# A change to a kernel

A Trainium2 kernel in raw Bass. Each change is traced through the code before it is run; then its result is given, and at the end why.

## The inputs

The reference program's inputs, by name, type and shape:

~~~text
x: float32 [32, 64, 256]
ctx_1024: float32 [32, 64, 128]
fside_BxSx2_0: float32 [32, 64, 2]
L0_xattn_Wq: float32 [256, 256]
L0_xattn_Wkv: float32 [128, 512]
L0_xattn_Wout: float32 [256, 256]
L0_xattn_bout: float32 [256]
L0_ffn_W1: float32 [1024, 256]
L0_ffn_b1: float32 [1024]
L0_ffn_W2: float32 [256, 1024]
L0_ffn_b2: float32 [256]
L0_ffn_s_act1: float32 [1]
L0_ffn_s_act2: float32 [1]
~~~

## The kernel

This version passes the check below. Parts that the changes do not touch are left out, as marked.

~~~python
import numpy as np
BATCH, SEQ, DIM, CTX = 32, 64, 256, 128
HEADS = 32
HD = DIM // HEADS
FFN = 1024
TOK = BATCH * SEQ
P = 128
TILES = TOK // P
GROUPS = 4
HG = HEADS // GROUPS
WIDE = 512
WT = WIDE // P
NWIDE = TOK // WIDE
CHUNK = 256
NCHUNK = TOK // CHUNK
KD = DIM // P
FT = FFN // P
HP = HEADS // 2
VC = HD + 1
AVN = 2 * 2 * VC
def _build(nc, t):
    import concourse.bass as bass
    from concourse import mybir
    f32, f16, bf16 = mybir.dt.float32, mybir.dt.float16, mybir.dt.bfloat16
    ALU = mybir.AluOpType
    ACT = mybir.ActivationFunctionType
    AX = mybir.AxisListType
    ReduceOp = bass.bass_isa.ReduceOp
    EPS = 1e-5
    ROUND = 1.5 * 2.0 ** 23
    SMIN, SMAX = -8.0, 7.0
    UMAX = 15.0
    QOFF = 128.0
    I32 = 2.0 ** 31
    FREQ = (1.0, float(np.float32(10000.0) ** np.float32(-0.5)))
    TWO_PI_HI = 6.28125
    TWO_PI_LO = float(2 * np.pi - 6.28125)
    PI_IN = 3.1415925
    SM_SCALE = float(1.0 / np.sqrt(HD).astype(np.float32))
    def sb(name, shape, dt=f32):
        return nc.alloc_sbuf_tensor(name, shape, dt)
    def sem(name):
        return nc.alloc_semaphore(name)
# ... lines 44 to 64 left out
    w1f = trig_or_ffn[:, 0:4 * WIDE]
    w2f = sb("w2f", [P, 4 * WIDE])
# ... lines 67 to 69 left out
    boutp = sb("boutp", [1, 3, DIM], bf16)
    bout_rows = sb("bout_rows", [3, DIM], bf16)
# ... lines 72 to 110 left out
    on = trigT_or_o[:, 0:DIM].rearrange("p (s h d) -> p s h d", h=HP, s=2)
    oT = trigT_or_o[:, DIM:2 * DIM].rearrange("p (e s q) -> p e s q", s=2, e=2)
    rs = sb("rs", [P, TILES])
    rnd = sb("rnd", [P, 2])
# ... lines 115 to 123 left out
    SW, ISW, C12, IC12, IS12, UA = (sc[:, 2 * i:2 * i + 2] for i in range(6))
# ... lines 125 to 128 left out
    r2 = proj_w_or_b[0:1, DIM:2 * DIM]
    r2p = proj_w_or_b[0:1, 512:896].bitcast(bf16).rearrange("p (i n) -> p i n", i=3)
    r2rows = proj_w_or_b[0:3, 896:1024].bitcast(bf16)
    ones3 = sb("ones3", [3, P], bf16)
    qk_scr = nc.dram_tensor("qk_scr", [2 * GROUPS, HG, 16, TOK], f16).ap()
    ksw_scr = nc.dram_tensor("ksw_scr", [GROUPS, P, TOK], f16).ap()
    ps = nc.alloc_psum_tensor("ps", [P, 8, 512], f32)
# ... lines 136 to 143 left out
        sem(n) for n in ("trig_arg", "trig_ok", "trigT_ps", "trigT_sb", "tab_ps", "tab_sb"))
# ... lines 145 to 147 left out
        sem(n) for n in ("var_ok", "rstd_ok", "nmr_ok", "xln_ok", "xT_ps", "xT_sb"))
# ... lines 149 to 151 left out
    lo_ok = [sem("qlo_ok"), sem("klo_ok")]
    scr_ok = [sem(f"scr{n}_ok") for n in range(NWIDE)]
    zeros_ok = sem("zeros_ok")
    ld_max = [sem("ld_max0"), sem("ld_max1")]
    ld_main = [sem("ld_main0"), sem("ld_main1")]
    s_ps, s_red = sem("s_ps"), sem("s_red")
    m_ps, m_sb, m_row = sem("m_ps"), sem("m_sb"), sem("m_row")
    st_ps, exp_ok, phi_ok, plo_ok = sem("st_ps"), sem("exp_ok"), sem("phi_ok"), sem("plo_ok")
    vm_ok = sem("vm_ok")
    av_ps, on_ok, rd_ok = sem("av_ps"), sem("on_ok"), sem("rd_ok")
    ot_ps, ot_sb = sem("ot_ps"), sem("ot_sb")
    wo_ps, x1_ok = sem("wo_ps"), sem("x1_ok")
    bout_ok, ld_bout, ld_rows = sem("bout_ok"), sem("ld_bout"), sem("ld_rows")
    wm_ok, wma_ok, isw_ok, wr_ok, wu_ok, wq_ok, bu_ok = (
        sem(n) for n in ("wm_ok", "wma_ok", "isw_ok", "wr_ok", "wu_ok", "wq_ok", "bu_ok"))
    ld_w2, st_ok = sem("ld_w2"), sem("st_ok")
    r2_ps, r2_read, r2_ok, r2_ld = sem("r2_ps"), sem("r2_read"), sem("r2_ok"), sem("r2_ld")
    var2_ok, rstd2_ok, xq_ok, xqT_ps, xqT_sb = (
        sem(n) for n in ("var2_ok", "rstd2_ok", "xq_ok", "xqT_ps", "xqT_sb"))
    h_ps, h_sb, h_ok, y_ps, y_ok = (sem(n) for n in ("h_ps", "h_sb", "h_ok", "y_ps", "y_ok"))
    out_ok = [sem("out0_ok"), sem("out1_ok")]
    x_tiles = t["x"].rearrange("(n p) d -> p n d", p=P)
    out_tiles = t["out"].rearrange("(n p) d -> p n d", p=P)
    ds = bass.ds
    LD_MISC = 16 * 5
    STORES = 16 * 4
    MAX_LOADS, MAIN_LOADS = 16 * (HG + 1), 16 * (HG + 2)
    TAIL = TILES // 4
    ZERO_PARTS = 4
    TABLE_BANKS = (0, 1, 2, 3)
    PARTS2 = ((0, TILES - WT), (TILES - WT, TILES))
    def lagged(it, j, lag):
        if j >= lag:
            return None if isinstance(it, int) and it == TAIL else (it, j - lag)
        return None if isinstance(it, int) and it == 0 else (it - 1, j - lag + 4)
    with nc.Block() as block:
        @block.sync
        def _(sp):
# ... lines 190 to 192 left out
            sp.dma_start(wk[:, :], t["wk"]).then_inc(ld_wk, 16)
            sp.dma_start(x_sb[:, WT:TILES, :], x_tiles[:, WT:TILES, :]).then_inc(ld_x, 16)
            sp.dma_start(wq[:, :, :], t["wq"].rearrange("(k p) n -> p k n", p=P)).then_inc(ld_wq, 16)
            sp.dma_start(ctxT[:, WIDE:TOK], t["ctxT"][:, WIDE:TOK]).then_inc(ld_ctx, 16)
# ... lines 197 to 205 left out
            def store_scratch(n):
                tok = slice(n * WIDE, (n + 1) * WIDE)
                for w in (1, 0):
                    sp.wait_ge(hi_ok[w], n + 1)
                    sp.wait_ge(lo_ok[w], n + 1)
                    sp.dma_start(qk_scr[w * GROUPS:(w + 1) * GROUPS].rearrange("g h (i x) t -> (g h i) x t", x=4)[:, :, tok],
                                 hl[n][w].rearrange("p e a t -> p (e a) t")).then_inc(scr_ok[n], 16)
                    if w:
                        for a in range(2):
                            sp.dma_start(ksw_scr.rearrange("g (r e a) t -> (g r) e a t", e=2, a=2)[:, :, 1 - a, tok],
                                         hl[n][1][:, :, a, :]).then_inc(scr_ok[n], 16)
            q_scr, k_scr = qk_scr[0:GROUPS], qk_scr[GROUPS:]
            def load_max_operands(tok0, b):
                tk = ds(tok0, CHUNK)
                for h in range(HG):
                    sp.dma_start(qk[16 * h:16 * h + 16, b, GROUPS:, h, :],
                                 k_scr[:, h].rearrange("g r t -> r g t")[:, :, tk]).then_inc(ld_max[b], 16)
                sp.dma_start(qst[:, b, :, :], q_scr.rearrange("g h r t -> (h r) g t")[:, :, tk]
                             ).then_inc(ld_max[b], 16)
            def load_main_operands(tok0, b):
                tk = ds(tok0, CHUNK)
                for h in range(HG):
                    sp.dma_start(qk[16 * h:16 * h + 16, b, 0:GROUPS, h, :],
                                 q_scr[:, h].rearrange("g r t -> r g t")[:, :, tk]).then_inc(ld_main[b], 16)
                sp.dma_start(kst[:, b, :, :], k_scr.rearrange("g h r t -> (h r) g t")[:, :, tk]
                             ).then_inc(ld_main[b], 16)
                sp.dma_start(ksw[:, b, :, :], ksw_scr.rearrange("g r t -> r g t")[:, :, tk]
                             ).then_inc(ld_main[b], 16)
# ... lines 234 to 236 left out
            sp.wait_ge(zeros_ok, 3)
            load_max_operands(0, 0)
            sp.wait_ge(scr_ok[1], STORES)
            load_main_operands(0, 0)
            store_scratch(2)
            sp.wait_ge(prod_half, 4 * NWIDE)
            sp.dma_start(w1f.rearrange("p (k n) -> p k n", k=KD),
                         t["w1"].rearrange("(k p) n -> p k n", p=P)).then_inc(ld_wf, 16)
            store_scratch(3)
            sp.wait_ge(bout_ok, 3)
            for i in range(3):
                sp.dma_start(bout_rows[i:i + 1, :], boutp[0:1, i, :]).then_inc(ld_rows, 16)
            def max_row(it, j):
                sp.wait_ge(m_sb, 4 * it + j + 1)
                sp.dma_start(mgrp[0:P:32, j % 2, :, :], mrow[:, j % 2, :]).then_inc(m_row, 16)
            def loads(it, last):
                max_row(it, 0)
                if isinstance(it, int) and it == 0:
                    sp.wait_ge(zeros_ok, 3 + ZERO_PARTS)
                    load_max_operands(CHUNK, 1)
                load_main_operands(it * 4 * P + CHUNK, 1)
                max_row(it, 1)
                if not last:
                    load_max_operands(it * 4 * P + 2 * CHUNK, 0)
                max_row(it, 2)
                if not last:
                    load_main_operands(it * 4 * P + 2 * CHUNK, 0)
                max_row(it, 3)
                if not last:
                    load_max_operands(it * 4 * P + 3 * CHUNK, 1)
            loads(0, False)
            sp.wait_ge(scr_ok[2], STORES)
# ... lines 269 to 271 left out
            loads(NCHUNK // 2 - 1, True)
            sp.wait_ge(r2_ok, 3)
            for i in range(3):
                sp.dma_start(r2rows[i:i + 1, :], r2p[0:1, i, :]).then_inc(r2_ld, 16)
            for n in range(NWIDE):
                for b in range(2):
                    sp.wait_ge(y_ok, 2 * n + b + 1)
# ... lines 279 to 281 left out
            for o in out_ok:
                sp.wait_ge(o, 16 * NWIDE)
        @block.gpsimd
        def _(pool):
            pool.memset(mhalf[:, :], -0.5).then_inc(consts_ok, 1)
            pool.memset(neg128[:, :], -QOFF).then_inc(consts_ok, 1)
            pool.memset(ones3[:, :], 1.0).then_inc(consts_ok, 1)
            pool.memset(rnd[:, 0:1], ROUND).then_inc(consts_ok, 1)
            pool.memset(rnd[:, 1:2], -ROUND).then_inc(consts_ok, 1)
            pool.memset(ones[:, :], 1.0).then_inc(zeros_ok, 1)
            pool.memset(qk[:, 0, 0:GROUPS, :, :].bitcast(f32), 0.0).then_inc(zeros_ok, 1)
            def rstd1(part, first, last):
                pool.wait_ge(var_ok, part + 1)
                nc.gpsimd.tensor_tensor(rstd[:, first:last], ve[:, first:last], mhalf[:, first:last],
                                        ALU.pow).then_inc(rstd_ok, 1)
            def max_of_weights(i, count):
                pool.wait_ge(wm_ok, count)
                pool.wait_ge(rstd_ok, 2)
                nc.gpsimd.partition_all_reduce(wmaxa[:, i:i + 1], wmax[:, i:i + 1], P, ReduceOp.absmax
                                               ).then_inc(wma_ok, 1)
                pool.wait_ge(wma_ok, count)
            def clear_part(i):
                size = 2 * GROUPS // ZERO_PARTS
                pool.memset(qk[:, 1, i * size:(i + 1) * size, :, :].bitcast(f32), 0.0).then_inc(zeros_ok, 1)
            def rotate(n):
                for o, w in enumerate((1, 0)):
                    for h, op in enumerate((ALU.subtract, ALU.add)):
                        pool.wait_ge(prod_half, 4 * n + 2 * o + h + 1)
                        nc.gpsimd.tensor_tensor(rot[w][:, h * WIDE:(h + 1) * WIDE], prod[:, 2 * h, :],
                                                prod[:, 2 * h + 1, :], op).then_inc(rot_half, 1)
                if n < 2:
                    clear_part(ZERO_PARTS - 2 + n)
                if n == NWIDE - 1:
                    pool.wait_ge(xT_ps, KD * NWIDE)
                    pool.memset(xln_or_v[:, :], 0.0).then_inc(dch2, 1)
                pool.wait_ge(hi_ok[0], n + 1)
                nc.gpsimd.tensor_tensor(hl[n][0][:, :, 1, :], rot[0].rearrange("p (e t) -> p e t", e=2),
                                        hl[n][0][:, :, 0, :], ALU.subtract).then_inc(lo_ok[0], 1)
            pool.wait_ge(consts_ok, 5)
            rstd1(0, 0, WT)
            pool.memset(qk[:, 0, GROUPS:, :, :].bitcast(f32), 0.0).then_inc(zeros_ok, 1)
            for i in range(ZERO_PARTS - 2):
                clear_part(i)
            rstd1(1, WT, TILES)
            for n in range(NWIDE):
                rotate(n)
            pool.wait_ge(dch2, 1)
            pool.wait_ge(lo_ok[0], NWIDE)
            for b in range(2):
                v = vmov[64 * b:64 * b + 64, :, 0, :].rearrange("p u (h s e c) -> p u h s e c", s=2, e=2, c=VC)
                for u in range(2):
                    pool.memset(v[:, u, :, b, :, HD], 1.0).then_inc(dch2, 1)
            pool.wait_ge(dch2, 5)
            max_of_weights(1, 1)
            def low_part(it, ph):
                for g in range(GROUPS):
                    pool.wait_ge(phi_ok, GROUPS * (4 * it + ph) + g + 1)
                    cols = slice(512 * g, 512 * g + 512)
                    nc.gpsimd.tensor_tensor(p_lo[:, ph % 2, cols], p32[:, g, :], p_hi[:, ph % 2, cols],
                                            ALU.subtract).then_inc(plo_ok, 1)
            low_part(0, 0)
            low_part(0, 1)
            pool.wait_ge(plo_ok, 2 * GROUPS)
            max_of_weights(0, 2)
            low_part(0, 2)
            with pool.Fori(1, TAIL) as it:
                for j in range(4):
                    low_part(*lagged(it, j, 1))
            def rstd2(part):
                first, last = PARTS2[part]
                pool.wait_ge(var2_ok, part + 1)
                nc.gpsimd.tensor_tensor(rstd[:, first:last], ve[:, first:last], mhalf[:, first:last],
                                        ALU.pow).then_inc(rstd2_ok, 1)
            rstd2(0)
            low_part(TAIL - 1, 3)
            rstd2(1)
        @block.scalar
        def _(act):
            act.dma_start(ident[:, :], t["ident"]).then_inc(ld_id, 16)
            act.dma_start(sel[:, :], t["sel"]).then_inc(ld_id, 16)
            act.dma_start(wv[:, :], t["wv"]).then_inc(ld_wv, 16)
            act.wait_ge(consts_ok, 5)
            act.wait_ge(trig_arg, 1)
            nc.scalar.activation(trig[:, :], y8[:, :], ACT.Sin).then_inc(trig_ok, 1)
            def v_high(r):
                act.wait_ge(v_ps, r + 1)
                nc.scalar.activation(v_hi[:, r * WT:(r + 1) * WT, :].rearrange("p n d -> p (n d)"),
                                     ps[:, 6:8, :].rearrange("p b n -> p (b n)"), ACT.Copy).then_inc(vhi_ok, 1)
            def xT_copy(n):
                for k in range(KD):
                    act.wait_ge(xT_ps, KD * n + k + 1)
                    nc.scalar.activation(xT[:, k, ds(n * WIDE, WIDE)], ps[:, k, :], ACT.Copy).then_inc(xT_sb, 1)
            def norm1(n):
                if isinstance(n, int) and n < 2:
                    act.wait_ge(nmr_ok, n + 1)
                if not (isinstance(n, int) and n == 0):
                    act.wait_ge(xT_ps, KD * n)
                for i in range(WT):
                    ins = nc.scalar.activation(
                        xln[:, i, :], x_sb[:, ds(n * WT + i, 1), :].rearrange("p o d -> p (o d)"), ACT.Identity,
                        scale=rstd[:, ds(n * WT + i, 1)], bias=nmr[:, ds(n * WT + i, 1)])
                ins.then_inc(xln_ok, 1)
            def high_part(n, w):
                act.wait_ge(rot_half, 4 * n + 4 - 2 * w)
                if n == NWIDE - 1:
                    act.wait_ge(scr_ok[0], STORES)
                nc.scalar.activation(hl[n][w][:, :, 0, :], rot[w].rearrange("p (e t) -> p e t", e=2),
                                     ACT.Copy).then_inc(hi_ok[w], 1)
            norm1(0)
            xT_copy(0)
            act.wait_ge(trigT_ps, 1)
            nc.scalar.activation(trigT[:, :], ps[0:24, 2:4, :].bitcast(bf16).rearrange("p b n -> p (b n)"),
                                 ACT.Copy).then_inc(trigT_sb, 1)
            for i in range(8):
                act.wait_ge(tab_ps, i + 1)
                nc.scalar.activation(cs[:, i // 4, (i % 4) * WIDE:(i % 4 + 1) * WIDE],
                                     ps[:, TABLE_BANKS[i % 4], :], ACT.Copy).then_inc(tab_sb, 1)
            norm1(1)
            v_high(0)
            for n in range(NWIDE):
                high_part(n, 1)
                if n + 1 < NWIDE:
                    xT_copy(n + 1)
                high_part(n, 0)
                if n + 1 < NWIDE:
                    v_high(n + 1)
                if n + 2 < NWIDE:
                    norm1(n + 2)
            def weight_round():
                act.wait_ge(isw_ok, 1)
                nc.scalar.activation(w2f[:, :], w2f[:, :], ACT.Identity, scale=ISW[:, 1:2], bias=rnd[:, 0:1]
                                     ).then_inc(wr_ok, 1)
                act.wait_ge(wr_ok, 1)
                for w in range(2):
                    act.wait_ge(lo_ok[w], NWIDE)
                nc.scalar.activation(w2q.rearrange("p k n -> p (k n)"), w2f[:, :], ACT.Identity,
                                     bias=rnd[:, 1:2]).then_inc(wu_ok, 1)
            def exps(it, ph, gs):
                p = 4 * it + ph
                for g in gs:
                    act.wait_ge(st_ps, GROUPS * p + g + 1)
                    if not (isinstance(it, int) and p < 1):
                        act.wait_ge(plo_ok, GROUPS * (p - 1) + g + 1)
                    nc.scalar.activation(p32[:, g, :], ps[:, 2 + g % 2, :], ACT.Exp, scale=SM_SCALE
                                         ).then_inc(exp_ok, 1)
            def high_probs(it, ph, gs):
                p = 4 * it + ph
                for g in gs:
                    act.wait_ge(exp_ok, GROUPS * p + g + 1)
                    if isinstance(it, int) and p == 0 and g == 0:
                        act.wait_ge(scr_ok[2], STORES)
                    if not (isinstance(it, int) and p < 2) and g == 0:
                        act.wait_ge(av_ps, 2 * (p - 1))
                    nc.scalar.activation(p_hi[:, ph % 2, 512 * g:512 * g + 512], p32[:, g, :], ACT.Copy
                                         ).then_inc(phi_ok, 1)
            def v_copy(it, j):
                if isinstance(it, int) and 4 * it + j < 1:
                    act.wait_ge(dch2, 5)
                    act.wait_ge(vlo_ok, NWIDE)
                if not (isinstance(it, int) and 4 * it + j < 2):
                    act.wait_ge(av_ps, 2 * (4 * it + j - 1))
                for b in range(2):
                    for part, v in ((0, v_hi), (1, v_lo)):
                        dst = vmov[64 * b:64 * b + 64, j % 2, part, :].rearrange(
                            "p (h s e c) -> p h s e c", s=2, e=2, c=VC)[:, :, b, :, 0:HD]
                        src = v[64 * b:64 * b + 64, ds(it * 4 + j, 1), :].rearrange(
                            "p o (h e c) -> p (o h) e c", e=2, c=HD)
                        last = nc.scalar.activation(dst, src, ACT.Copy)
                last.then_inc(vm_ok, 1)
            def max_copy(it, ph):
                p = 4 * it + ph
                act.wait_ge(m_ps, p + 1)
                if not (isinstance(it, int) and p < 2):
                    act.wait_ge(m_row, 16 * (p - 1))
                nc.scalar.activation(mrow[:, ph % 2, :], ps[0:HEADS, 6, 256:384], ACT.Copy).then_inc(m_sb, 1)
            def oT_copy(it, ph):
                p = 4 * it + ph
                act.wait_ge(ot_ps, p + 1)
                if not (isinstance(it, int) and p < 1):
                    act.wait_ge(wo_ps, p)
                nc.scalar.activation(oT.rearrange("p e s q -> p s e q"),
                                     ps[:, 6, 0:256].rearrange("p (s e q) -> p s e q", s=2, e=2),
                                     ACT.Copy).then_inc(ot_sb, 1)
            def step(it, j):
                l, m, tail = lagged(it, j, 1), lagged(it, j, 3), isinstance(it, int) and it == TAIL
                if l:
                    v_copy(*l)
                if l:
                    exps(*l, (0, 1,))
                if l:
                    high_probs(*l, (0,))
                if m:
                    oT_copy(*m)
                if l:
                    high_probs(*l, (1,))
                if l:
                    exps(*l, (2,))
                if not tail:
                    max_copy(it, j)
                if l:
                    high_probs(*l, (2,))
                if l:
                    exps(*l, (3,))
                if l:
                    high_probs(*l, (3,))
                if isinstance(it, int) and it == 0:
                    if j == 0:
                        weight_round()
            for j in range(4):
                step(0, j)
            with act.Fori(1, TAIL) as it:
                for j in range(4):
                    step(it, j)
            def xqT_copy(n):
                act.wait_ge(xqT_ps, n + 1)
                if n > 1:
                    act.wait_ge(h_ps, FT * (n - 1))
                nc.scalar.activation(xqT[n % 2][:, :, :].rearrange("p k t -> p (k t)"), ps[:, 0, :].bitcast(bf16),
                                     ACT.Copy).then_inc(xqT_sb, 1)
            def hidden(n):
                for f in range(FT):
                    act.wait_ge(h_ps, FT * n + f + 1)
                    if f == 0 and n > 1:
                        act.wait_ge(y_ps, 2 * (n - 1))
                    nc.scalar.activation(hq[n % 2][:, f, :], ps[:, 1 + f % 4, :], ACT.Identity, scale=UA[:, 0:1],
                                         bias=b1u[:, f:f + 1]).then_inc(h_sb, 1)
                    if f == 5 and n and n + 1 < NWIDE:
                        xqT_copy(n + 1)
            step(TAIL, 0)
            step(TAIL, 1)
            xqT_copy(0)
            step(TAIL, 2)
            act.wait_ge(bu_ok, 1)
            for n in range(NWIDE):
                hidden(n)
                if n == 0:
                    xqT_copy(1)
        @block.vector
        def _(dve):
            V = nc.vector
            chain = [0]
            def link(ins):
                chain[0] += 1
                ins.then_inc(dch, 1)
                dve.wait_ge(dch, chain[0])
            dve.wait_ge(ld_pos, 16)
            y = y8[:, :].rearrange("p (n s q f) -> p n s q f", s=2, q=2, f=2)
            for f in range(2):
                V.tensor_scalar(y[:, :, 0, :, f], pos_sb[:, :, :], FREQ[f], float(np.pi / 2), ALU.mult, ALU.add)
                ins = V.tensor_scalar(y[:, :, 1, :, f], pos_sb[:, :, :], FREQ[f], None, ALU.mult)
            link(ins)
            link(V.tensor_scalar(k8[:, :], y8[:, :], float(1 / (2 * np.pi)), ROUND, ALU.mult, ALU.add))
            link(V.tensor_scalar(k8[:, :], k8[:, :], ROUND, None, ALU.subtract))
            link(V.scalar_tensor_tensor(out=y8[:, :], in0=k8[:, :], scalar=-TWO_PI_HI, in1=y8[:, :],
                                        op0=ALU.mult, op1=ALU.add))
# ... lines 537 to 539 left out
            def row_stats(tile):
                V.bn_stats(bnst[:, ds(tile, 1), :].rearrange("p o s -> p (o s)"),
                           x_sb[:, ds(tile, 1), :].rearrange("p o d -> p (o d)")).then_inc(bn_ok, 1)
            def variance(part, first, last, rows, done):
                dve.wait_ge(bn_ok, rows)
                b, m, v = bnst[:, first:last, :], mv[:, first:last, :], ve[:, first:last]
                V.tensor_tensor(m[:, :, 1], b[:, :, 1], b[:, :, 4], ALU.subtract)
                V.tensor_tensor(m[:, :, 0], b[:, :, 1], b[:, :, 4], ALU.add)
                V.scalar_tensor_tensor(out=v, in0=b[:, :, 2], scalar=EPS * DIM, in1=b[:, :, 5],
                                       op0=ALU.add, op1=ALU.add).then_inc(ag_ok, 1)
                dve.wait_ge(ag_ok, 2 * part + 1)
                V.tensor_tensor(m[:, :, 1], m[:, :, 1], m[:, :, 1], ALU.mult)
                V.tensor_scalar(m[:, :, 0], m[:, :, 0], 0.5, None, ALU.mult)
                V.tensor_scalar(v, v, 1.0 / DIM, None, ALU.mult).then_inc(ag_ok, 1)
                dve.wait_ge(ag_ok, 2 * part + 2)
                V.scalar_tensor_tensor(out=v, in0=m[:, :, 1], scalar=0.25, in1=v,
                                       op0=ALU.mult, op1=ALU.add).then_inc(done, 1)
            def three_parts(row, parts, done):
                for i in range(3):
                    V.tensor_copy(parts[:, i, :], row).then_inc(done, 1)
                    dve.wait_ge(done, i + 1)
                    if i < 2:
                        link(V.tensor_tensor(row, row, parts[:, i, :], ALU.subtract))
            def mean_over_deviation(part, first, last):
                dve.wait_ge(rstd_ok, part + 1)
                V.scalar_tensor_tensor(out=nmr[:, first:last], in0=mv[:, first:last, 0], scalar=-1.0,
                                       in1=rstd[:, first:last], op0=ALU.mult, op1=ALU.mult).then_inc(nmr_ok, 1)
            def v_low(r):
                dve.wait_ge(vhi_ok, r + 1)
                V.tensor_tensor(v_lo[:, r * WT:(r + 1) * WT, :].rearrange("p n d -> p (n d)"),
                                ps[:, 6:8, :].rearrange("p b n -> p (b n)"),
                                v_hi[:, r * WT:(r + 1) * WT, :].rearrange("p n d -> p (n d)"),
                                ALU.subtract).then_inc(vlo_ok, 1)
            def k_low(n):
                dve.wait_ge(hi_ok[1], n + 1)
                V.tensor_tensor(hl[n][1][:, :, 1, :], rot[1].rearrange("p (e t) -> p e t", e=2),
                                hl[n][1][:, :, 0, :], ALU.subtract).then_inc(lo_ok[1], 1)
            def weight_max(i):
                dve.wait_ge((ld_wf, ld_w2)[i], 16)
                V.tensor_reduce(wmax[:, i:i + 1], (w1f, w2f[:, :])[i], AX.X, ALU.max,
                                apply_absolute_value=True).then_inc(wm_ok, 1)
            def weight_scale(i):
                dve.wait_ge(wma_ok, 2 - i)
                link(V.tensor_scalar(SW[:, i:i + 1], wmaxa[:, i:i + 1], 1.0 / SMAX, None, ALU.mult))
                V.reciprocal(ISW[:, i:i + 1], SW[:, i:i + 1]).then_inc(isw_ok, 1)
            def biases():
                dve.wait_ge(ld_misc, LD_MISC)
                V.reciprocal(IS12, s12[:, :])
                link(V.tensor_tensor(C12, s12[:, :], SW, ALU.mult))
                link(V.reciprocal(IC12, C12))
                V.tensor_tensor(UA[:, 0:1], C12[:, 0:1], IS12[:, 1:2], ALU.mult)
                V.tensor_scalar(b1i[:, :], b1[:, :], IC12[:, 0:1], -I32, ALU.mult, ALU.max)
                link(V.tensor_scalar(b2i[:, :], b2[:, :], IC12[0:1, 1:2], -I32, ALU.mult, ALU.max))
                V.tensor_scalar(b1i[:, :], b1i[:, :], I32, ROUND, ALU.min, ALU.add)
                link(V.tensor_scalar(b2i[:, :], b2i[:, :], I32, ROUND, ALU.min, ALU.add))
                V.tensor_scalar(b1i[:, :], b1i[:, :], ROUND, UA[:, 0:1], ALU.subtract, ALU.mult)
                link(V.tensor_scalar(b2i[:, :], b2i[:, :], ROUND, None, ALU.subtract))
                V.tensor_scalar(b1u[:, :], b1i[:, :], QOFF, None, ALU.add).then_inc(bu_ok, 1)
            def weight_round():
                link(V.tensor_scalar(w1f, w1f, ISW[:, 0:1], ROUND, ALU.mult, ALU.add))
                V.tensor_scalar(w1q.rearrange("p k n -> p (k n)"), w1f, ROUND, SMIN, ALU.subtract, ALU.max
                                ).then_inc(wu_ok, 1)
            def weight_clip(i):
                dve.wait_ge(wu_ok, 2 - i)
                q = (w1q, w2q)[i].rearrange("p k n -> p (k n)")
                V.tensor_scalar(q, q, SMIN, SMAX, ALU.max, ALU.min).then_inc(wq_ok, 1)
            def products(n, w):
                o = 1 - w
                if True:
                    dve.wait_ge(proj_ps[w], n + 1)
                    for h in range(2):
                        if not (isinstance(n, int) and n == 0 and o == 0):
                            dve.wait_ge(rot_half, 4 * n + 2 * o + h - 1)
                        for eo, trg in ((0, h), (1, 1 - h)):
                            ins = V.tensor_tensor(prod[:, 2 * h + eo, :], ps[:, 2 + 2 * w + eo, :],
                                                  cs[:, trg, ds(n * WIDE, WIDE)], ALU.mult)
                        ins.then_inc(prod_half, 1)
            dve.wait_ge(ld_x0, 16)
# ... lines 618 to 631 left out
            dve.wait_ge(ld_x, 16)
            with dve.Fori(1, NWIDE) as n:
                for i in range(WT):
                    row_stats(n * WT + i)
            variance(1, WT, TILES, TILES, var_ok)
            dve.wait_ge(tab_sb, 8)
            for n in range(NWIDE):
                products(n, 1)
                if n == 0:
                    mean_over_deviation(1, WT, TILES)
                v_low(n)
                if n == 2:
                    dve.wait_ge(ld_bout, 16)
                    three_parts(bout[:, :], boutp, bout_ok)
                if n == 3:
                    weight_max(1)
                products(n, 0)
                k_low(n)
            def reduces(it, ph, gs):
                p = 4 * it + ph
                for g in gs:
                    dve.wait_ge(s_ps, GROUPS * p + g + 1)
                    V.tensor_reduce(nmax[:, ph % 2, HG * g:HG * g + HG],
                                    ps[:, g % 2, :].rearrange("p (h k) -> p h k", k=SEQ), AX.X, ALU.max,
                                    negate=True).then_inc(s_red, 1)
            def normalise(it, ph):
                p = 4 * it + ph
                dve.wait_ge(av_ps, 2 * (p + 1))
                for e in range(2):
                    av = ps[64 * e:64 * e + 64, 4:6, 0:HP // 2 * AVN].rearrange(
                        "p b (h e c) -> p b h e c", e=2, c=VC)[:, :, :, e, :]
                    V.reciprocal(rden[64 * e:64 * e + 64, :].rearrange("p (b h) -> p b h", b=2),
                                 av[:, :, :, HD]).then_inc(rd_ok, 1)
                dve.wait_ge(rd_ok, 2 * (p + 1))
                if not (isinstance(it, int) and p < 1):
                    dve.wait_ge(ot_ps, p)
                for e in range(2):
                    for q in range(2):
                        av = ps[64 * e:64 * e + 64, 4:6, 0:HP // 2 * AVN].rearrange(
                            "p b (h s e c) -> p b h s e c", s=2, e=2, c=VC)[:, :, :, q, e, :]
                        rd = rden[64 * e:64 * e + 64, :].rearrange("p (b h s) -> p b h s", b=2, s=2)[:, :, :, q]
                        ins = V.tensor_tensor(
                            on[64 * e:64 * e + 64, q, :, :].rearrange("p (b h) d -> p b h d", b=2),
                            av[:, :, :, 0:HD], rd.unsqueeze(3).to_broadcast([64, 2, HP // 2, HD]), ALU.mult)
                ins.then_inc(on_ok, 1)
            def residual(it, ph):
                p = 4 * it + ph
                dve.wait_ge(wo_ps, p + 1)
                xt = x_sb[:, ds(p, 1), :].rearrange("p o d -> p (o d)")
                V.tensor_tensor(xt, ps[:, 7, 0:DIM], xt, ALU.add).then_inc(x1_ok, 1)
            def step(it, j):
                tail = isinstance(it, int) and it == TAIL
                if (m := lagged(it, j, 3)):
                    normalise(*m)
                if tail and j == 1:
                    norm2_factors(0)
                    norm2(0)
                if not tail:
                    reduces(it, j, (0, 1))
                if (l := lagged(it, j, 4)):
                    residual(*l)
                if not tail:
                    reduces(it, j, (2, 3))
                if isinstance(it, int) and it == 0:
                    if j == 0:
                        weight_scale(1)
                    if j == 1:
                        weight_max(0)
                    if j == 2:
                        weight_clip(1)
                    if j == 3:
                        weight_scale(0)
                        biases()
                if (m := lagged(it, j, 4)):
                    dve.wait_ge(x1_ok, 4 * m[0] + m[1] + 1)
                    row_stats(4 * m[0] + m[1])
                if isinstance(it, int) and it == TAIL:
                    after_tail_step(j)
            def norm2_factors(part):
                first, last = PARTS2[part]
                dve.wait_ge(rstd2_ok, part + 1)
                V.tensor_scalar(rs[:, first:last], rstd[:, first:last], IS12[:, 0:1], None, ALU.mult).then_inc(rs_ok, 1)
            def norm2(n):
                dve.wait_ge(rs_ok, 1 if n < NWIDE - 1 else 2)
                for i in range(WT):
                    tl = n * WT + i
                    ins = V.tensor_scalar(xq[:, i, :], x_sb[:, tl, :], mv[:, tl, 0:1], rs[:, tl:tl + 1],
                                          ALU.subtract, ALU.mult)
                ins.then_inc(xqa_ok, 1)
                if n:
                    dve.wait_ge(xqT_ps, n)
                dve.wait_ge(xqa_ok, n + 1)
                V.tensor_scalar(xq16[:, :, :], xq[:, :, :], ROUND, ROUND, ALU.add, ALU.subtract).then_inc(xqb_ok, 1)
                dve.wait_ge(xqb_ok, n + 1)
                V.tensor_scalar(xq16[:, :, :], xq16[:, :, :], SMIN, SMAX, ALU.max, ALU.min).then_inc(xq_ok, 1)
            def clip_hidden(n, fs):
                for f in fs:
                    dve.wait_ge(h_sb, FT * n + f + 2)
                    h = hq[n % 2][:, f:f + 2, :]
                    V.tensor_scalar(h, h, QOFF, QOFF + UMAX, ALU.max, ALU.min).then_inc(h_ok, 1)
            def finish(n, b):
# ... lines 733 to 735 left out
                V.scalar_tensor_tensor(
                    out=outt[:, n % 2, 2 * b:2 * b + 2, :].rearrange("p n d -> p (n d)"),
                    in0=ps[:, 5 + b, :], scalar=C12[:, 1:2],
                    in1=x_sb[:, n * WT + 2 * b:n * WT + 2 * b + 2, :].rearrange("p n d -> p (n d)"),
                    op0=ALU.mult, op1=ALU.add).then_inc(y_ok, 1)
            def constant_row():
                dve.wait_ge(r2_ps, 1)
                V.tensor_tensor(r2[:, :], ps[0:1, 1, 0:DIM], b2i[:, :], ALU.add).then_inc(r2_read, 1)
            def after_tail_step(j):
                if j == 0:
                    variance(2, *PARTS2[0], TILES + PARTS2[0][1], var2_ok)
                    weight_round()
                    weight_clip(0)
                if j == 1:
                    constant_row()
                if j == 2:
                    norm2(1)
                if j == 3:
                    dve.wait_ge(r2_read, 1)
                    three_parts(r2[:, :], r2p, r2_ok)
                    variance(3, *PARTS2[1], 2 * TILES, var2_ok)
                    clip_hidden(0, range(0, FT // 2, 2))
            for j in range(4):
                step(0, j)
            with dve.Fori(1, TAIL) as it:
                for j in range(4):
                    step(it, j)
            for j in range(4):
                step(TAIL, j)
            clip_hidden(0, range(FT // 2, FT, 2))
            for n in range(NWIDE):
                if n == 1:
                    norm2_factors(1)
                if n + 2 < NWIDE:
                    norm2(n + 2)
                for b in range(2):
                    if n + 1 < NWIDE:
                        clip_hidden(n + 1, range(4 * b, 4 * b + 4, 2))
                    finish(n, b)
        @block.tensor
        def _(pe):
            T = nc.tensor
# ... lines 778 to 794 left out
            def project_k(n):
                if n:
                    pe.wait_ge(prod_half, 4 * n - 2)
                for eo in range(2):
                    ins = T.matmul(ps[:, 4 + eo, :], wk[:, eo * P:(eo + 1) * P],
                                   ctxT[:, n * WIDE:(n + 1) * WIDE], start=True, stop=True)
                ins.then_inc(proj_ps[1], 1)
# ... lines 802 to 833 left out
            for n in range(1, NWIDE):
# ... lines 835 to 837 left out
                project_q(n)
            def max_logits(it, ph, gs):
                p, b = 4 * it + ph, ph // 2
                if gs[0] == 0:
                    pe.wait_ge(ld_max[b], MAX_LOADS * (it + 1))
                for g in gs:
                    if not (isinstance(it, int) and GROUPS * p + g < 2):
                        pe.wait_ge(s_red, GROUPS * p + g - 1)
                    for s in range(2):
                        c = (ph % 2) * P + s * SEQ
                        ins = T.matmul(ps[64 * s:64 * s + 64, g % 2, :], qst[:, b, g, c:c + SEQ],
                                       qk[:, b, GROUPS + g, :, c:c + SEQ], start=True, stop=True)
                    ins.then_inc(s_ps, 1)
            def logits(it, ph, gs):
                p, b = 4 * it + ph, ph // 2
                if gs[0] == 0:
                    pe.wait_ge(ld_main[b], MAIN_LOADS * (it + 1))
                for g in gs:
                    if not (isinstance(it, int) and GROUPS * p + g < 2):
                        pe.wait_ge(exp_ok, GROUPS * p + g - 1)
                    for st, mo in ((kst, qk), (ksw, qk)):
                        for s in range(2):
                            c = (ph % 2) * P + s * SEQ
                            T.matmul(ps[64 * s:64 * s + 64, 2 + g % 2, :], st[:, b, g, c:c + SEQ],
                                     mo[:, b, g, :, c:c + SEQ], start=(st is kst), stop=False)
                if gs[0] == 0:
                    pe.wait_ge(m_row, 16 * (p + 1))
                for g in gs:
                    R = slice(32 * g, 32 * g + 1)
                    for s in range(2):
                        ins = T.matmul(ps[64 * s:64 * s + 64, 2 + g % 2, :], ones[R, :],
                                       mgrp[R, ph % 2, :, s * SEQ:s * SEQ + SEQ], start=False, stop=True)
                    ins.then_inc(st_ps, 1)
            def max_transpose(it, ph):
                p = 4 * it + ph
                pe.wait_ge(s_red, GROUPS * (p + 1))
                if not (isinstance(it, int) and p < 3):
                    pe.wait_ge(ot_sb, p - 2)
                T.transpose(ps[0:HEADS, 6, 256:384], nmax[:, ph % 2, :], ident[:, :]).then_inc(m_ps, 1)
            def attend(it, ph, half):
                p = 4 * it + ph
                if half == 0:
                    pe.wait_ge(vm_ok, p + 1)
                    if not (isinstance(it, int) and p < 1):
                        pe.wait_ge(on_ok, p)
                pe.wait_ge(plo_ok, GROUPS * p + 2 * half + 2)
                for hp in range(HP // 2 * half, HP // 2 * (half + 1)):
                    out = ps[:, 4 + hp // 8, (hp % 8) * AVN:(hp % 8 + 1) * AVN]
                    for i, (pr, part) in enumerate(((p_hi, 0), (p_hi, 1), (p_lo, 0))):
                        ins = T.matmul(out, pr[:, ph % 2, hp * P:(hp + 1) * P],
                                       vmov[:, ph % 2, part, hp * AVN:(hp + 1) * AVN],
                                       start=(i == 0), stop=(i == 2))
                    if hp % 8 == 7:
                        ins.then_inc(av_ps, 1)
            def o_transposes(it, ph, copied):
                p = 4 * it + ph
                pe.wait_ge(on_ok, p + 1)
                pe.wait_ge(m_sb, copied)
                if not (isinstance(it, int) and p < 1):
                    pe.wait_ge(ot_sb, p)
                for s in range(2):
                    ins = T.transpose(ps[:, 6, s * P:(s + 1) * P], on[:, s, :, :].rearrange("p h d -> p (h d)"), ident[:, :])
                ins.then_inc(ot_ps, 1)
            def out_project(it, ph):
                p = 4 * it + ph
                pe.wait_ge(ot_sb, p + 1)
                if isinstance(it, int) and p == 0:
                    pe.wait_ge(ld_misc, LD_MISC)
                    pe.wait_ge(ld_rows, 48)
                if not (isinstance(it, int) and p < 1):
                    pe.wait_ge(x1_ok, p)
                for e in range(2):
                    T.matmul(ps[:, 7, 0:DIM], oT[:, e, :, :].rearrange("p s q -> p (s q)"), wo[:, e, :],
                             start=(e == 0), stop=False)
                ins = T.matmul(ps[:, 7, 0:DIM], ones3[:, :], bout_rows[:, :], start=False, stop=True)
                ins.then_inc(wo_ps, 1)
            def step(it, j):
                tail = isinstance(it, int) and it == TAIL
                l, a, o, w = (lagged(it, j, lag) for lag in (1, 2, 3, 4))
                if not tail:
                    max_logits(it, j, (0, 1,))
                if w:
                    out_project(*w)
                if a:
                    attend(*a, 0)
                if not tail:
                    max_logits(it, j, (2, 3,))
                if l:
                    logits(*l, (0, 1,))
                if o:
                    o_transposes(*o, TILES if tail else 4 * it + j)
                if a:
                    attend(*a, 1)
                if l:
                    logits(*l, (2,))
                if l:
                    logits(*l, (3,))
                if not tail:
                    max_transpose(it, j)
            for j in range(4):
                step(0, j)
            with pe.Fori(1, TAIL) as it:
                for j in range(4):
                    step(it, j)
            def constant_row():
                pe.wait_ge(wq_ok, 1)
                for f in range(FT):
                    ins = T.matmul(ps[0:1, 1, 0:DIM], neg128[:, :], w2q[:, f, :], start=(f == 0), stop=(f == FT - 1))
                ins.then_inc(r2_ps, 1)
            def xq_transposes(n):
                pe.wait_ge(xq_ok, n + 1)
                if n:
                    pe.wait_ge(xqT_sb, n)
                for k in range(KD):
                    for i in range(WT):
                        c = k * WIDE + i * P
                        ins = T.transpose(ps[:, 0, :].bitcast(bf16)[:, c:c + P], xq16[:, i, k * P:(k + 1) * P],
                                          ident16[:, :])
                ins.then_inc(xqT_ps, 1)
            def ffn1(n, f):
                if f == 0:
                    pe.wait_ge(xqT_sb, n + 1)
                if n or f > 3:
                    pe.wait_ge(h_sb, FT * n + f - 3)
                for k in range(KD):
                    ins = T.matmul(ps[:, 1 + f % 4, :], w1q[:, k, f * P:(f + 1) * P], xqT[n % 2][:, k, :],
                                   start=(k == 0), stop=(k == KD - 1))
                ins.then_inc(h_ps, 1)
            def ffn2(n, i):
                if i == 0:
                    pe.wait_ge(h_ok, FT // 2 * (n + 1))
                if i % 2 == 0 and n:
                    pe.wait_ge(y_ok, 2 * n - 1 + i // 2)
# ... lines 971 to 980 left out
            step(TAIL, 1)
            xq_transposes(0)
            step(TAIL, 2)
            pe.wait_ge(wq_ok, 2)
            pe.wait_ge(r2_read, 1)
            for f in range(FT // 2):
                ffn1(0, f)
            step(TAIL, 3)
            for f in range(FT // 2, FT):
                ffn1(0, f)
            xq_transposes(1)
            for n in range(NWIDE):
                for f in range(FT):
                    if n + 1 < NWIDE:
                        ffn1(n + 1, f)
                    if f % 2:
                        ffn2(n, f // 2)
                    if f == 5 and n + 2 < NWIDE:
                        xq_transposes(n + 2)
def kernel(**inputs):
    import concourse.bacc as _bacc
# ... lines 1002 to 1030 left out
    for name, v in lay.items():
        v = np.ascontiguousarray(v)
        arrays[f"in_{name}"] = v
        t[name] = nc.dram_tensor(f"in_{name}", v.shape, _mybir.dt.from_np(v.dtype), kind="ExternalInput").ap()
    t["out"] = nc.dram_tensor("out_y", (TOK, DIM), _mybir.dt.float32, kind="ExternalOutput").ap()
# ... lines 1036 to 1039 left out
~~~

## The check

Each version is built for the chip and then run in the instruction-level simulator with its race detector on. The run must end, and the outputs must be finite and agree with the reference within bounds. A version can fail by a data race, a semaphore race, a deadlock, NaN or inf, wrong values, a read of memory that it has not written, or a refusal by the build. The simulator fills memory that was never written with NaN and refuses most reads of bytes that still belong to an earlier tile.

## Change 1, to the kernel above

~~~diff
--- before.py
+++ after.py
@@ -243,9 +243,6 @@
             sp.dma_start(w1f.rearrange("p (k n) -> p k n", k=KD),
                          t["w1"].rearrange("(k p) n -> p k n", p=P)).then_inc(ld_wf, 16)
             store_scratch(3)
-            sp.wait_ge(bout_ok, 3)
-            for i in range(3):
-                sp.dma_start(bout_rows[i:i + 1, :], boutp[0:1, i, :]).then_inc(ld_rows, 16)
             def max_row(it, j):
                 sp.wait_ge(m_sb, 4 * it + j + 1)
                 sp.dma_start(mgrp[0:P:32, j % 2, :, :], mrow[:, j % 2, :]).then_inc(m_row, 16)
@@ -256,6 +253,10 @@
                     load_max_operands(CHUNK, 1)
                 load_main_operands(it * 4 * P + CHUNK, 1)
                 max_row(it, 1)
+                if isinstance(it, int) and it == 0:
+                    sp.wait_ge(bout_ok, 3)
+                for i in range(3):
+                    sp.dma_start(bout_rows[i:i + 1, :], boutp[0:1, i, :]).then_inc(ld_rows, 16)
                 if not last:
                     load_max_operands(it * 4 * P + 2 * CHUNK, 0)
                 max_row(it, 2)
@@ -325,6 +326,8 @@
             rstd1(1, WT, TILES)
             for n in range(NWIDE):
                 rotate(n)
+                if n == 1:
+                    max_of_weights(1, 1)
             pool.wait_ge(dch2, 1)
             pool.wait_ge(lo_ok[0], NWIDE)
             for b in range(2):
@@ -332,7 +335,6 @@
                 for u in range(2):
                     pool.memset(v[:, u, :, b, :, HD], 1.0).then_inc(dch2, 1)
             pool.wait_ge(dch2, 5)
-            max_of_weights(1, 1)
             def low_part(it, ph):
                 for g in range(GROUPS):
                     pool.wait_ge(phi_ok, GROUPS * (4 * it + ph) + g + 1)
@@ -396,8 +398,8 @@
                 act.wait_ge(tab_ps, i + 1)
                 nc.scalar.activation(cs[:, i // 4, (i % 4) * WIDE:(i % 4 + 1) * WIDE],
                                      ps[:, TABLE_BANKS[i % 4], :], ACT.Copy).then_inc(tab_sb, 1)
+            v_high(0)
             norm1(1)
-            v_high(0)
             for n in range(NWIDE):
                 high_part(n, 1)
                 if n + 1 < NWIDE:
@@ -407,10 +409,10 @@
                     v_high(n + 1)
                 if n + 2 < NWIDE:
                     norm1(n + 2)
+            act.wait_ge(isw_ok, 1)
+            nc.scalar.activation(w2f[:, :], w2f[:, :], ACT.Identity, scale=ISW[:, 1:2], bias=rnd[:, 0:1]
+                                 ).then_inc(wr_ok, 1)
             def weight_round():
-                act.wait_ge(isw_ok, 1)
-                nc.scalar.activation(w2f[:, :], w2f[:, :], ACT.Identity, scale=ISW[:, 1:2], bias=rnd[:, 0:1]
-                                     ).then_inc(wr_ok, 1)
                 act.wait_ge(wr_ok, 1)
                 for w in range(2):
                     act.wait_ge(lo_ok[w], NWIDE)
@@ -640,13 +642,15 @@
                 if n == 0:
                     mean_over_deviation(1, WT, TILES)
                 v_low(n)
-                if n == 2:
+                if n == 1:
+                    weight_max(1)
+                if n == 3:
                     dve.wait_ge(ld_bout, 16)
                     three_parts(bout[:, :], boutp, bout_ok)
-                if n == 3:
-                    weight_max(1)
                 products(n, 0)
                 k_low(n)
+                if n == 2:
+                    weight_scale(1)
             def reduces(it, ph, gs):
                 p = 4 * it + ph
                 for g in gs:
@@ -693,8 +697,6 @@
                 if not tail:
                     reduces(it, j, (2, 3))
                 if isinstance(it, int) and it == 0:
-                    if j == 0:
-                        weight_scale(1)
                     if j == 1:
                         weight_max(0)
                     if j == 2:
~~~

### Trace

1. Hunks in order.
 - Sync queue: the wait `bout_ok, 3` and the three DMAs boutp -> bout_rows (`ld_rows`, +16 each) leave the straight-line part.
 - They reappear inside `loads(it, last)` after `max_row(it, 1)`. The `if` covers the wait only; the `for i in range(3)` is outside it.
 - Pool: `max_of_weights(1, 1)` moves from after the vmov memsets to after `rotate(1)`. It touches wmax/wmaxa column 1, `wm_ok`, `wma_ok`.
 - Scalar: `v_high(0)` comes before `norm1(1)`. It touches PSUM banks 6 and 7, v_hi, `v_ps`, `vhi_ok`.
 - Scalar: the first w2f rounding and its `isw_ok` wait move from `weight_round` in step(0, 0) to before all steps.
 - Vector: `weight_max(1)` moves from n == 3 to n == 1, `three_parts(bout)` from n == 2 to n == 3, and `weight_scale(1)` from step(0, 0) to the end of n == 2.

2. Does the first bout_rows load still arrive before its reader? In loads(0, False), the sync queue waits `m_sb` >= 2, sends max row 1, waits `bout_ok` >= 3, then starts three DMAs. `bout_ok` reaches 3 in the vector engine's n == 3 trip, before any reduce, and that trip needs nothing from `loads`. The reader is `out_project` at p = 0, run in PE step (1, 0) because its lag is 4. It does `pe.wait_ge(ld_rows, 48)`. Three increments of 16 give exactly 48, so the first load is complete before the first read. This half closes.

3. How often does the DMA loop now run? TILES = 16, TAIL = 4, NCHUNK = 8. `loads(0, False)` is printed, and so is `loads(NCHUNK // 2 - 1, True)`, which is loads(3, True). The middle trips sit in lines left out (269 to 271). The `for` has no guard, so bout_rows is written at it = 0 and again at it = 3 on printed lines alone, and at each middle trip if the omitted loop calls `loads`, as its place suggests. The before version wrote it once. `ld_rows` rises to at least 96 over the printed calls.

4. Can those extra increments meet the wait for 48 wrongly? The second write needs at least `m_sb` >= 6 in a trip it = 1, and `m_sb` >= 14 at it = 3. Those come from `max_copy`, which needs the `m_ps` of `max_transpose`, issued on PE after the step (1, 0) wait has passed. So only the first 48 can satisfy that wait. No semaphore race here.

5. Are the later writes ordered with the reads in `out_project`? Every call reads `bout_rows[:, :]` as the moving operand of the third matmul. Its ld_rows wait is under `isinstance(it, int) and p == 0`, so later reads have no wait on `ld_rows`.
 Trip it = 3: the sync queue passes `m_sb` >= 4*3+1+1 = 14. That was posted by max_copy(3, 1) after PE's max_transpose(3, 1), the last instruction of PE step (3, 1). `out_project` for (2, 1), p = 9, was issued earlier in that step, and matmuls complete in program order, so the reads up to p = 9 are done.
 Next, PE step (3, 2) runs max_logits(3, 2, (0, 1)) and then out_project(2, 2), p = 10. The latter reads bout_rows, while the sync queue has just started three DMAs writing its rows.

6. Could another wait order p = 10 after the writes? max_logits(3, 2) waits `ld_max[1]` >= MAX_LOADS * 4; the load for that trip was issued by the preceding trip after its `max_row(.., 3)`, ahead of these DMAs. out_project(2, 2) waits `ot_sb` >= 11 and `x1_ok` >= 10, which come from the scalar and vector engines, neither of which waits on `ld_rows`.
 logits(3, 1), later in the step, waits `m_row` >= 16 * 14. That counts the max-row DMA started before the bout_rows DMAs and says nothing of theirs. Completion on one queue is not in issue order either; the Trainium skill's page on DMA bandwidth and descriptors says that only the full completion increment shows data has landed. Nothing orders the write before the read.

7. Could the read be ordered before the write? The write needs only max_transpose(3, 1), which precedes out_project(2, 2) on PE. The next sync wait that covers step (3, 2) is max_row(3, 2), `m_sb` >= 15, and it stands after the bout_rows DMAs. Neither direction holds. The same applies at it = 1 with out_project(0, 2), if the middle loop calls `loads`. The bytes rewritten are the same as those present, since boutp is not rewritten in printed code, so values may well survive; but a write and a read of the same SBUF bytes are unordered on every schedule. This is a data race.

8. The weight chain. Vector n == 1: `weight_max(1)` waits `ld_w2` >= 16, then posts `wm_ok` = 1 before products(1, 0). The w2f load is in lines left out, so its issue point cannot be checked. Pool finishes rotate(1) only after products(1, 0), so wm_ok is already 1; `rstd_ok` >= 2 was posted by rstd1(1). `wma_ok` becomes 1. Vector products(2, 0) needs rotate(2) on pool, which follows the reduction, and the reduction needs nothing later from vector. weight_scale(1) at the end of n == 2 waits `wma_ok` >= 2 - 1 = 1. No cycle in the printed lines.

9. w2f and the scalar engine. The early ACTIVATE waits `isw_ok` >= 1, posted after the reciprocal of SW column 1; the vector read of w2f completed before `wm_ok`, hence before this. `isw_ok` reaches 2 only through weight_scale(0) at step (0, 3), long after. The in-place result is read in weight_round after `wr_ok` >= 1. rnd was covered by `consts_ok` >= 5. The w2q write keeps its `lo_ok` waits for both operands. Column 0 of wmax is written by weight_max(0) while column 1 has already been reduced; pool's second reduction waits `wm_ok` >= 2. Closed on the printed names.

10. Does `v_high(0)` before `norm1(1)` hang? norm1(1) waits `nmr_ok` >= 2, posted in vector trip 0 before v_low(0), without need of v_high. v_high(0) waits `v_ps` >= 1. The PE order of v_round(0) against x_transposes(1) is left out: if x_transposes(1) came first, it would need norm1(1) and a cycle would form. The printed lines do not show this, so it stays a lesser, open risk.

11. `three_parts` at n == 3 still waits `ld_bout` >= 16, waits `bout_ok` for each part, and links its subtracts. The sync wait for 3 at it = 0 orders the first copy. Nothing new fails.

12. Weighing: the certain fault is the unguarded bout_rows DMA loop inside `loads`, repeated while PE reads bout_rows in out_project with no wait on `ld_rows`. The possible hang in step 10 rests on unseen lines and ranks below it. The forecast is that the race detector reports a DMA write to bout_rows against the PE read.

Verdict before the run: it fails with a data race (chance of passing: 4 in 100).

### Result

The version failed with a data race.

~~~text
RaceCondition: Single-core race (core 0)
WRITE(bout_rows) without proper synchronization with prior op READ(bout_rows) which is PE instruction #481, but this WRITE is only synchronized with PE instructions through #474. The current op is SDMA packets on HWDGE queue of SP (qSPDynamicHW) engines 0,1,2,3,4,5,6,7,8,9,10,11,12,13,14,15 (#116 on engine 0).
Prior Instruction I-2578 :  PE Matmult out=[dt.float32@ps_set+3584:[[4096, 128], [1, 256]]] in=[dt.bfloat16@bout_rows_set:[[256, 3], [1, 256]], dt.bfloat16@ones3_set:[[128, 3], [1, 128]]] start_tensor_calc=False stop_tensor_calc=True tile_size=(32, 128) tile_position=(0, 0)  update:S[wo_ps]++1
Current Instruction I-247 :  SP DMACopy out=[dt.bfloat16@bout_rows_set:[[256, 1], [16, 16], [1, 16]]] in=[dt.bfloat16@boutp_set:[[768, 1], [16, 16], [1, 16]]] queue=qSPDynamicHW mode=Copy oob_is_err=True cce_op=AluOpType.bypass single_packet=False ant_dge_precooked=False  update:S[ld_rows]+=16
~~~

## Trying a fix

Steps 3, 5 and 7 found this fault. The SP DMACopy into bout_rows is the unguarded repeat. PE is synchronized through #474, `max_transpose(it, 1)`; four matmuls of `max_logits` and three of `out_project` reach the READ, #481. The counts fit it = 1, p = 2.

~~~diff
--- before.py
+++ after.py
@@ -256,6 +256,6 @@
                 if isinstance(it, int) and it == 0:
                     sp.wait_ge(bout_ok, 3)
-                for i in range(3):
-                    sp.dma_start(bout_rows[i:i + 1, :], boutp[0:1, i, :]).then_inc(ld_rows, 16)
+                    for i in range(3):
+                        sp.dma_start(bout_rows[i:i + 1, :], boutp[0:1, i, :]).then_inc(ld_rows, 16)
                 if not last:
                     load_max_operands(it * 4 * P + 2 * CHUNK, 0)
~~~

The three DMAs run only in `loads(0, False)`, after `bout_ok` reaches 3, so `ld_rows` ends at 48 and no later write meets a read. The failing run got as far as the repeated write, which suggests that the moved weight chain and `v_high(0)` do not deadlock early. A fault in the later trips or the tail could still be hidden, but the change moves nothing there, so that risk is small. Chance of passing: 94 in 100.

The patched version passed the check.

The patched version passed, in the simulator only; it was not run on a chip. The patch cures the reported race: `bout_rows` is loaded once, and the later place of that load and the rest of the change stay. The run does not show the other hunks safe one by one. The trip it = 1 rests on left-out lines, where `loads` is likely called. The guarded `ld_rows` wait in `out_project` is another place to mend.

## Why change 1 failed

The rule, from the message, is that a write needs synchronization with a prior read of the same bytes. In the passing kernel the rows were written once, before `loads(0, False)` and any `out_project`, so no write followed a read.

On a chip the accesses would be unordered too, but boutp is not rewritten in printed lines, so the same bytes are stored again. Damage seems unlikely; no chip run was made.

The trace in hindsight. The forecast before the run was right. Step 5 decided it, with step 7 extending it to it = 1, the likely reported trip.

Step 2, "It does `pe.wait_ge(ld_rows, 48)`", is false on the code's own convention: `lagged(it, j, 4)` gives None at it = 0, a non-int `it - 1` in the Fori, and 3 at TAIL, so the guard never holds in printed lines. Step 4's "the step (1, 0) wait has passed" falls with it. The first copy is likely covered by `ld_max[0]` >= MAX_LOADS * 2: those loads follow it on the same engines, and the Trainium skill's page on DMA bandwidth and descriptors makes each increment land after that engine's earlier writes. The patched version keeps this order and passed.

Step 3 guessed the middle calls, which the ids support: the printed PE steps before (2, 2) alone hold 722 instructions, if the ids count executed ones. Step 10 rested on left-out lines; the patched version ran to its end, so that order did not hang in the simulator.

To carry over. When a one-time load is moved into a helper called in every loop trip, check that the DMAs, and not only their wait, are under the first-trip guard, and that any repeated write is ordered after the reads before it and before the reads that follow it. Check also that an `isinstance(it, int)` guard on a wait can be true for the arguments that actually reach it.
